# A change to a kernel

A Trainium2 kernel in raw Bass. Each change is traced through the code before it is run; then its result is given, and at the end why.

## The inputs

The reference program's inputs, by name, type and shape:

~~~text
x: float32 [16, 256, 128]
ctx_1024: float32 [16, 64, 128]
L0_xattn_Wq: float32 [128, 128]
L0_xattn_bq: float32 [128]
L0_xattn_Wk: float32 [128, 128]
L0_xattn_bk: float32 [128]
L0_xattn_Wv: float32 [128, 128]
L0_xattn_bv: float32 [128]
L0_xattn_Wo: float32 [128, 128]
L0_xattn_bo: float32 [128]
L0_ffn_Wr: float32 [128, 8]
L0_ffn_br: float32 [8]
L0_ffn_W1: float32 [8, 128, 512]
L0_ffn_b1: float32 [8, 512]
L0_ffn_W2: float32 [8, 512, 128]
L0_ffn_b2: float32 [8, 128]
~~~

## The kernel

This version passes the check below. Parts that the changes do not touch are left out, as marked.

~~~python
import numpy as np
import concourse.bass as bass
from concourse import mybir
from contextlib import ExitStack
F32 = mybir.dt.float32
F32R = mybir.dt.float32r
U32 = mybir.dt.uint32
ALU = mybir.AluOpType
ACT = mybir.ActivationFunctionType
AX_X = mybir.AxisListType.X
P = 128
HEADS = 16
SLOTS = 4
EPS = 1e-5
_WIDTHS = [("ident", P), ("wq_t", P), ("wk_t", P), ("wr", 8), ("bq_col", 1), ("bk_col", 1), ("head_mask", SLOTS),
           ("half_mask", 2), ("max_rows", 2), ("v_fill", 32), ("wv_t", P), ("wo_t", P),
# ... lines 17 to 23 left out
FIRST_W = COL["wv_t"][0]
def xattn_moe_kernel(nc, x, ctx_t, consts, experts, out):
    B, TOK, D = x.shape
    KEYS = ctx_t.shape[2]
    QT = TOK // P
    HD = D // HEADS
# ... lines 30 to 32 left out
    HALF = P // 2
    GROUPS = 4
    PAIRS = HEADS // 2
    SCALE = 1.0 / float(np.sqrt(np.float32(HD)))
    assert D == P and QT == 2 and 2 * KEYS == P and HD == 8 and SLOTS == 4 and B == 16
    with ExitStack() as ctx:
        def sb(name, shape, dt=F32):
            return ctx.enter_context(nc.sbuf_tensor(name, shape, dt))
        def psum(name):
            return ctx.enter_context(nc.psum_tensor(name, [P, 2, TOK], F32))
        def sem(name):
            return ctx.enter_context(nc.semaphore(name))
        cst = sb("cst", [P, CONST_W])
        ctx_sb = sb("ctx_sb", [P, B, KEYS])
        x_sb = sb("x_sb", [P, B, QT, D])
# ... lines 48 to 52 left out
        mv1 = sb("mv1", [P, B, QT, 2])
        rstd1 = sb("rstd1", [P, B, QT, 1])
        ve1 = sb("ve1", [P, B, QT, 1])
        nm1 = sb("nm1", [P, B, QT, 1])
        shift1 = sb("shift1", [P, B, QT, 1])
# ... lines 58 to 61 left out
        xn1 = sb("xn1", [P, B, QT, D])
# ... lines 63 to 65 left out
        k_parts = sb("k_parts", [P, 2, B * KEYS], F32R)
        k_stack = sb("k_stack", [P, SLOTS, B * KEYS])
        k_all = sb("k_all", [P, SLOTS, B * KEYS], F32R)
        k_diag = sb("k_diag", [P, SLOTS, B, 2, KEYS], F32R)
        v_all = sb("v_all", [P, B, PAIRS, 2 * HD, 2])
        negmax = sb("negmax", [P, 2, QT, HEADS])
        negmax_t = sb("negmax_t", [HEADS, 2, TOK], F32R)
        probs_t = sb("probs_t", [P, PAIRS, TOK])
# ... lines 74 to 92 left out
        bank_a, bank_b, bank_c, bank_d, bank_e, bank_f, bank_g, bank_q = [psum(f"bank_{k}") for k in "abcdefgq"]
        MAX_BANK = [bank_a, bank_b, bank_c, bank_d]
        SCORE_BANK = [bank_e, bank_f, bank_a, bank_b]
        UP_BANK = [bank_c, bank_d]
        def const(name):
            a, b = COL[name]
            return cst[:, a:b]
        def const_col(name, k):
            a = COL[name][0] + k
            return cst[:, a:a + 1]
        def b1_of(par, c):
            return ew[:, par, F + c:F + c + 1]
        def w2_of(par, c):
            return ew[:, par, F + FC + c * D:F + FC + (c + 1) * D]
        def b2_of(par):
            return ew[:, par, F + FC + F:EW]
# ... lines 109 to 124 stand in the diff
        down_in = [sem(f"down_in{k}") for k in range(2)]
        y_out = [sem(f"y_out{k}") for k in range(2)]
        numer_in = sem("numer_in")
        denom_in = sem("denom_in")
        qzero_done = sem("qzero_done")
        klo_done = sem("klo_done")
# ... lines 131 to 137 stand in the diff
        max_done = sem("max_done")
        qlo_done = sem("qlo_done")
        inv_done = sem("inv_done")
        x1_done = sem("x1_done")
        st2_raw = sem("st2_raw")
        st2_done = sem("st2_done")
        route_done = sem("route_done")
        top_done = sem("top_done")
        id_done = sem("id_done")
        y_done = sem("y_done")
# ... lines 148 to 154 stand in the diff
        maxt_done = sem("maxt_done")
        hid_done = sem("hid_done")
        exp_done = sem("exp_done")
        heads_out = sem("heads_out")
        xn2t_done = sem("xn2t_done")
        k_proj = sem("k_proj")
        v_proj = sem("v_proj")
        bv_proj = sem("bv_proj")
# ... lines 163 to 177 left out
        kdiag_done = sem("kdiag_done")
        vfill_done = sem("vfill_done")
        ve1_done = sem("ve1_done")
        rstd1_done = sem("rstd1_done")
        ve2_done = sem("ve2_done")
        rstd2_done = sem("rstd2_done")
        xn2_done = sem("xn2_done")
        attn_done = sem("attn_done")
        xbo_done = sem("xbo_done")
        x1b2_done = sem("x1b2_done")
# ... lines 188 to 195 stand in the diff
            def load_x(k):
# ... lines 197 to 218 stand in the diff
                    sp.wait_ge(qzero_done, 1)
                if n >= 2:
                    sp.wait_ge(s_done, GROUPS * (n - 1))
# ... lines 222 to 227 stand in the diff
            def stack_max(n):
                par = n % 2
                sp.wait_ge(maxt_done, n + 1)
                if n >= 2:
                    sp.wait_ge(s_done, GROUPS * (n - 1))
                sp.dma_start(q_stack[3::32, par].bitcast(F32), negmax_t[:, par, :].bitcast(F32)
                             ).then_inc(max_in[par], 16)
            def split_heads(n):
                sp.wait_ge(heads_out, n + 1)
                if n >= 1:
                    sp.wait_ge(inv_done, n)
                sp.dma_start(denom[:], heads_sb[1::2]).then_inc(denom_in, 16)
                if n >= 1:
                    sp.wait_ge(attn_done, n)
                sp.dma_start(numer[:], heads_sb[0::2]).then_inc(numer_in, 16)
            def load_expert(n):
                par = n % 2
                sp.wait_ge(id_done, n + 1)
                if n >= 2:
                    sp.wait_ge(down_done, n - 1)
                    sp.wait_ge(x1b2_done, n - 1)
                e = sp.value_load(expert_id[0:1, par, 0:1], min_val=0, max_val=NE - 1)
                for a, b, landed in ((0, F + FC, up_in), (F + FC, EW, down_in)):
                    sp.dma_start(ew[:, par, a:b], experts[bass.ds(e, 1), :, a:b].rearrange("o p c -> p (o c)")
                                 ).then_inc(landed[par], 16)
            def store_y(n):
                par = n % 2
                sp.wait_ge(y_done, n + 1)
# ... lines 256 to 261 stand in the diff
                    split_heads(t - 2)
                if live(t - 4):
# ... lines 264 to 278 stand in the diff
        def _(pool):
            nc.gpsimd.memset(minus_half[:], -0.5).then_inc(half_set, 1)
            nc.gpsimd.memset(eps_sb[:], EPS).then_inc(half_set, 1)
            nc.gpsimd.memset(minus_one[:], -1.0).then_inc(half_set, 1)
            nc.gpsimd.memset(k_stack[:, :, 4 * KEYS:], 0.0).then_inc(kzero_pool, 1)
            def scale1(a, b):
                group = slice(a, b)
                def like(c):
                    return c[:].unsqueeze(1).unsqueeze(3).to_broadcast([P, b - a, QT, 1])
                pool.wait_ge(st1_done, b)
                nc.gpsimd.tensor_tensor(ve1[:, group], mv1[:, group, :, 1:2], like(eps_sb), ALU.add
                                        ).then_inc(ve1_done, b - a)
                pool.wait_ge(ve1_done, b)
                nc.gpsimd.tensor_tensor(rstd1[:, group], ve1[:, group], like(minus_half), ALU.pow
                                        ).then_inc(rstd1_done, b - a)
                if a >= ON_DVE:
                    nc.gpsimd.tensor_tensor(nm1[:, group], mv1[:, group, :, 0:1], like(minus_one), ALU.mult
                                            ).then_inc(nm1_done, b - a)
                    pool.wait_ge(nm1_done, b - ON_DVE)
                    pool.wait_ge(rstd1_done, b)
                    nc.gpsimd.tensor_tensor(shift1[:, group], nm1[:, group], rstd1[:, group], ALU.mult
                                            ).then_inc(shift1_done, b - a)
            def norm2(n):
                par = n % 2
                pool.wait_ge(st2_done, n + 1)
                nc.gpsimd.tensor_tensor(ve2[:, par], mv2[:, par, :, 1:2], eps_sb[:].unsqueeze(2), ALU.add
                                        ).then_inc(ve2_done, 1)
                pool.wait_ge(ve2_done, n + 1)
                nc.gpsimd.tensor_tensor(rstd2[:, par], ve2[:, par], minus_half[:].unsqueeze(2), ALU.pow
                                        ).then_inc(rstd2_done, 1)
                pool.wait_ge(rstd2_done, n + 1)
                if n >= 2:
                    pool.wait_ge(tr2_done, n - 1)
# ... lines 312 to 327 stand in the diff
                    pool.wait_ge(bo_done, 1)
                if n >= 2:
                    pool.wait_ge(x1_done, n - 1)
                nc.gpsimd.tensor_tensor(x_bo[:, n % 2], x_sb[:, n],
                                        bo_all[:].unsqueeze(1).to_broadcast([P, QT, D]), ALU.add
                                        ).then_inc(xbo_done, 1)
            def normalise_heads(n):
                pool.wait_ge(inv_done, n + 1)
                pool.wait_ge(numer_in, 16 * (n + 1))
                if n >= 1:
                    pool.wait_ge(o_proj, n)
                nc.gpsimd.tensor_tensor(attn_t[:], numer[:], inv_sum[:], ALU.mult).then_inc(attn_done, 1)
            def add_b2(n):
                par = n % 2
                pool.wait_ge(down_in[par], 16 * (n // 2 + 1))
                if n >= 1:
                    pool.wait_ge(y_done, n)
                nc.gpsimd.tensor_tensor(x1_b2[:], x1[:, par], b2_of(par).unsqueeze(1).to_broadcast([P, QT, D]),
# ... lines 346 to 404 stand in the diff
                    nc.scalar.activation(xn1[:, n, q, :], x_sb[:, n, q, :], ACT.Identity, bias=shift1[:, n, q, :],
                                         scale=rstd1[:, n, q, :]).then_inc(xn1_act, 1)
            def high_q(n):
                par = n % 2
                act.wait_ge(q_proj, n + 1)
                if n >= 2:
                    act.wait_ge(qstack_in[par], 48 * (n // 2))
                    act.wait_ge(smax_done, n - 1)
                nc.scalar.activation(q_parts[:, par, 0, :], bank_q[:, 1, :], ACT.Identity,
                                     bias=const("bq_col")).then_inc(qhi_done, 1)
            def exp_group(n, g):
                act.wait_ge(s_done, GROUPS * n + g + 1)
                if g == 0 and n >= 1:
                    act.wait_ge(pv_done, n)
                nc.scalar.activation(probs_t[:, 2 * g:2 * g + 2, :], SCORE_BANK[g][:], ACT.Exp,
                                     scale=SCALE).then_inc(exp_done, 1)
            def copy_heads(n):
# ... lines 422 to 425 left out
                nc.scalar.copy(heads_sb[:], bank_g[:]).then_inc(heads_out, 1)
            def xn2_transposed(n):
# ... lines 428 to 432 left out
                nc.scalar.activation(xn2_t[:, par, :], bank_f[:, 0, :], ACT.Identity,
                                     accum_out=tok_sum[:, par:par + 1]).then_inc(xn2t_done, 1)
            def max_transposed(n):
                par = n % 2
                act.wait_ge(tmax_done, n + 1)
                if n >= 2:
                    act.wait_ge(max_in[par], 16 * (n // 2))
                nc.scalar.copy(negmax_t[:, par, :], bank_f[0:HEADS, 0, :]).then_inc(maxt_done, 1)
            def xn1_transposed(n):
                act.wait_ge(tr1_done, n + 1)
                if n >= 1:
                    act.wait_ge(q_proj, n)
                nc.scalar.copy(xn1_t[:], bank_e[:, 0, :]).then_inc(xn1t_done, 1)
            def relu(n, half):
                par = n % 2
                if half == 0:
                    act.wait_ge(up_in[par], 16 * (n // 2 + 1))
                    if n >= 1:
                        act.wait_ge(down_done, n)
                for c in (2 * half, 2 * half + 1):
                    act.wait_ge(up_done, 2 * n + half + 1)
                    nc.scalar.activation(hid_t[:, c, :], UP_BANK[half][:, c % 2, :], ACT.Relu,
                                         bias=b1_of(par, c)).then_inc(hid_done, 1)
# ... lines 456 to 494 stand in the diff
        def _(pe):
# ... lines 496 to 516 stand in the diff
                pe.wait_ge(cst_in[1], 16)
                nc.tensor.matmul(bank_f[:, 0, 0:P], const("bv_rep"), const("wo_t"), start=True, stop=True
                                 ).then_inc(bv_proj, 1)
# ... lines 520 to 527 stand in the diff
                    pe.wait_ge(exp_done, GROUPS * (n - 1))
                if n >= 6:
                    pe.wait_ge(hid_done, 4 * (n - 5))
                for q in range(QT):
                    for tile in range(4):
                        rows = slice(32 * tile, 32 * (tile + 1))
                        mm = nc.tensor.matmul(MAX_BANK[tile][:, q, :], q_parts[rows, par, 0, q * P:(q + 1) * P],
                                              k_all[rows, :, n * KEYS:(n + 1) * KEYS], start=True, stop=True,
                                              tile_position=(32 * tile, 0))
                mm.then_inc(smax_done, 1)
            def heads_product(n):
                if live(n - 4):
                    pe.wait_ge(y_done, n - 3)
                elif live(n - 2):
# ... lines 542 to 549 stand in the diff
                    mm = nc.tensor.matmul(bank_g[32 * tile:32 * (tile + 1), a, :],
                                          v_all[:, n, c].rearrange("p r k -> p (r k)"), probs_t[:, c, :],
                                          start=True, stop=True, tile_position=(0, 32 * tile))
                mm.then_inc(pv_done, 1)
            def logits(n):
                par = n % 2
                pe.wait_ge(xn2t_done, n + 1)
                if live(n + 4):
                    pe.wait_ge(qlo_done, n + 5)
                if n >= 1:
                    pe.wait_ge(route_done, n)
                nc.tensor.matmul(bank_q[0:1, 0, 0:NE], tok_sum[:, par:par + 1], const("wr"),
                                 start=True, stop=True).then_inc(logit_done, 1)
            def scores_t(n):
# ... lines 564 to 571 stand in the diff
                        pe.wait_ge(xn2t_done, n - 2)
                    if shalf == 1 and live(n + 1):
                        pe.wait_ge(max_done, 4 * (n + 1) + 2)
                    for low in range(2):
                        for i in range(2):
                            rows = slice(HALF * i, HALF * (i + 1))
                            slot = 2 * shalf + low
                            mm = nc.tensor.matmul(SCORE_BANK[2 * shalf + i][:, low, :],
                                                  k_diag[rows, slot, n].rearrange("p h k -> p (h k)"),
                                                  q_stack[rows, par, slot, :], start=True, stop=True)
                            if low == 1:
                                mm.then_inc(s_done, 1)
            def project_o(n):
                pe.wait_ge(attn_done, n + 1)
                if live(n + 1):
                    pe.wait_ge(heads_out, n + 2)
                elif live(n - 3):
                    pe.wait_ge(y_done, n - 2)
                for q in range(QT):
                    mm = nc.tensor.matmul(bank_g[:, 0, q * P:(q + 1) * P], attn_t[:, q * P:(q + 1) * P],
                                          const("wo_t"), start=True, stop=True)
                mm.then_inc(o_proj, 1)
            def project_q(n):
# ... lines 595 to 602 stand in the diff
                par = n % 2
# ... lines 604 to 611 stand in the diff
            def up(n, half):
                par = n % 2
                if half == 0:
                    pe.wait_ge(up_in[par], 16 * (n // 2 + 1))
                if live(n + 5):
                    pe.wait_ge(max_done, 4 * (n + 5) + 3 + half)
                elif n >= 1:
                    pe.wait_ge(hid_done, 4 * (n - 1) + 2 * half + 2)
                for c in (2 * half, 2 * half + 1):
                    mm = nc.tensor.matmul(UP_BANK[half][:, c % 2, :], ew[:, par, c * P:(c + 1) * P],
                                          xn2_t[:, par, :], start=True, stop=True)
                mm.then_inc(up_done, 1)
            def transpose1(n):
                if n < ON_DVE:
                    pe.wait_ge(xn1_dve, QT * (n + 1))
                else:
                    pe.wait_ge(xn1_act, QT * (n + 1 - ON_DVE))
                if live(n - 3):
                    pe.wait_ge(exp_done, GROUPS * (n - 3) + 1)
                if n >= 1:
                    pe.wait_ge(xn1t_done, n)
                for q in range(QT):
                    mm = nc.tensor.transpose(bank_e[:, 0, q * P:(q + 1) * P], xn1[:, n, q, :], ident)
                mm.then_inc(tr1_done, 1)
            def down(n, half):
                par = n % 2
                if half == 0:
                    pe.wait_ge(down_in[par], 16 * (n // 2 + 1))
                    if live(n + 2):
                        pe.wait_ge(x1_done, n + 3)
                    elif n >= 1:
                        pe.wait_ge(y_done, n)
                pe.wait_ge(hid_done, 4 * n + 2 * half + 2)
                for c in (2 * half, 2 * half + 1):
                    for q in range(QT):
                        mm = nc.tensor.matmul(bank_g[:, 0, q * P:(q + 1) * P], hid_t[:, c, q * P:(q + 1) * P],
                                              w2_of(par, c), start=(c == 0 and q == 0), stop=(c == FC - 1),
                                              skip_group_check=True)
                if half == 1:
                    mm.then_inc(down_done, 1)
            def transpose2(n):
                par = n % 2
                pe.wait_ge(xn2_done, QT * (n + 1))
                if live(n + 3):
                    pe.wait_ge(maxt_done, n + 4)
                elif live(n + 2):
                    pe.wait_ge(exp_done, GROUPS * (n + 2) + 2)
                else:
                    pe.wait_ge(xn2t_done, n)
                for q in range(QT):
# ... lines 662 to 693 stand in the diff
                    down(t - 5, 0)
                    down(t - 5, 1)
                if live(t - 3):
                    transpose2(t - 3)
        @block.vector
        def _(dve):
# ... lines 700 to 726 stand in the diff
            def normalise_x(n):
                dve.wait_ge(rstd1_done, n + 1)
                for q in range(QT):
                    nc.vector.tensor_scalar(xn1[:, n, q, :], x_sb[:, n, q, :], mv1[:, n, q, 0:1],
                                            rstd1[:, n, q, :], ALU.subtract, ALU.mult).then_inc(xn1_dve, 1)
            def add_y(n):
                par = n % 2
# ... lines 734 to 737 left out
                nc.vector.tensor_tensor(y_sb[:, par], bank_g[:, 0, :].rearrange("p (q d) -> p q d", q=QT),
                                        x1_b2[:], ALU.add).then_inc(y_done, 1)
            def reduce_max(n, tiles):
# ... lines 741 to 745 left out
                for tile in tiles:
                    nc.vector.tensor_reduce(negmax[:, par, :, SLOTS * tile:SLOTS * (tile + 1)],
                                            MAX_BANK[tile][:].rearrange("p q (s k) -> p q s k", k=KEYS),
                                            AX_X, ALU.max, negate=True).then_inc(max_done, 1)
            def route_logits(n):
# ... lines 751 to 753 left out
                nc.vector.scalar_tensor_tensor(out=route[:], in0=bank_q[0:1, 0, 0:NE], scalar=1.0 / TOK,
                                               in1=const("br_row")[0:1], op0=ALU.mult, op1=ALU.add
                                               ).then_inc(route_done, 1)
            def route_best(n):
                dve.wait_ge(route_done, n + 1)
# ... lines 759 to 763 left out
            def add_x1(n):
# ... lines 765 to 769 left out
                nc.vector.tensor_tensor(x1[:, par], bank_g[:, 0, :].rearrange("p (q d) -> p q d", q=QT),
                                        x_bo[:, par], ALU.add).then_inc(x1_done, 1)
            def stats2_of(n):
                par = n % 2
                dve.wait_ge(x1_done, n + 1)
                for q in range(QT):
                    st = nc.vector.bn_stats(stats2[:, par, q, :], x1[:, par, q, :])
                st.then_inc(st2_raw, 1)
# ... lines 778 to 780 left out
                for q in range(QT):
                    st = nc.vector.bn_aggr(mv2[:, par, q, :], stats2[:, par, q, :])
                st.then_inc(st2_done, 1)
            def stats1_of(n):
# ... lines 785 to 788 left out
                for q in range(QT):
                    st = nc.vector.bn_stats(stats1[:, par, q, :], x_sb[:, n, q, :])
                st.then_inc(st1_raw, 1)
                dve.wait_ge(st1_raw, n + 1)
                for q in range(QT):
                    st = nc.vector.bn_aggr(mv1[:, n, q, :], stats1[:, par, q, :])
                st.then_inc(st1_done, 1)
            def low_q(n):
                par = n % 2
                dve.wait_ge(qhi_done, n + 1)
                if n >= 2:
                    dve.wait_ge(qstack_in[par], 48 * (n // 2))
                nc.vector.scalar_tensor_tensor(
                    out=q_parts[:, par, 1, :], in0=bank_q[:, 1, :], scalar=const("bq_col"),
                    in1=q_parts[:, par, 0, :].bitcast(F32), op0=ALU.add, op1=ALU.subtract
                ).then_inc(qlo_done, 1)
            def invert_sums(n):
                dve.wait_ge(denom_in, 16 * (n + 1))
                if n >= 1:
                    dve.wait_ge(attn_done, n)
# ... lines 809 to 816 stand in the diff
                if live(t):
                    reduce_max(t, (0, 1))
                if live(t - 4):
                    route_logits(t - 4)
                if live(t):
# ... lines 822 to 848 stand in the diff
def kernel(**inputs):
    import concourse.bacc as _bacc
    from concourse.bass_utils import run_bass_kernel_spmd as _run
    a = {k: np.asarray(v) for k, v in inputs.items()}
    x, ctx = a["x"], a["ctx_1024"]
    B, TOK, D = x.shape
    KEYS = ctx.shape[1]
    W1, W2 = a["L0_ffn_W1"], a["L0_ffn_W2"]
    NE, _, F = W1.shape
    HD = D // HEADS
    f32 = np.float32
    feature = np.arange(D).reshape(2, 2, SLOTS, HD)
    rows_of = feature.transpose(0, 1, 3, 2).reshape(D)
    by_slot = feature.reshape(2, 2, 2, 2, HD)
# ... lines 863 to 867 left out
    parts["wk_t"][:] = a["L0_xattn_Wk"].T[:, rows_of]
    parts["wv_t"][:] = a["L0_xattn_Wv"].T[:, value_order]
# ... lines 870 to 874 left out
    parts["bk_col"][:, 0] = a["L0_xattn_bk"][rows_of]
    row = np.arange(P)
    h_of, s_of = (row // 32) % 2, row % SLOTS
    parts["head_mask"][:] = s_of[:, None] == np.arange(SLOTS)[None]
    parts["half_mask"][:] = h_of[:, None] == np.arange(2)[None]
    parts["max_rows"][:] = (h_of[:, None] == np.arange(2)[None]) & ((row % 32) == 3)[:, None]
    by_key = (row // KEYS)[:, None] == (np.arange(2 * HD) // HD)[None]
    parts["v_fill"][:, 1::2] = by_key
# ... lines 883 to 890 left out
    arrays = {"x": x, "ctx_t": ctx.transpose(0, 2, 1), "consts": consts, "experts": experts}
# ... lines 892 to 901 left out
~~~

## The check

Each version is built for the chip and then run in the instruction-level simulator with its race detector on. The run must end, and the outputs must be finite and agree with the reference within bounds. A version can fail by a data race, a semaphore race, a deadlock, NaN or inf, wrong values, a read of memory that it has not written, or a refusal by the build. The simulator fills memory that was never written with NaN and refuses most reads of bytes that still belong to an earlier tile.

## Change 1, to the kernel above

~~~diff
--- before.py
+++ after.py
@@ -109,16 +109,19 @@
         def flat(bank):
             return bank.rearrange("p a t -> p (a t)")
         XLOADS = [0, 1, 2, 4, 10, B]
-        KPIECES = [(0, 4), (4, 12), (12, B)]
-        KGROUPS = [(0, 4), (4, 10), (10, B)]
-        STATS_AT = {-3: (0,), -2: (1,), -1: (2,), 0: (3, 4), **{t: (t + 4,) for t in range(1, B - 4)}}
-        SCALE_AT = {-3: ((0, 1),), -2: ((1, 2),), -1: ((2, 3),), 0: ((3, 4),), **{t: ((t + 3, t + 4),) for t in range(1, B - 3)}}
-        XN_AT = {t: (t + 2,) for t in range(B - 2)}
+        PIECE = 4
+        CLOADS = [0, 4, 8, B]
+        STATS_AT = {-3: (0, 1), -1: (2,), 0: (3,), 1: (4,), 2: (5,), 3: (6, 7), 4: (8, 9),
+                    **{t: (t + 5,) for t in range(5, B - 5)}}
+        SCALE_AT = {-3: ((0, 1), (1, 2)), -1: ((2, 3),), 0: ((3, 4),), 1: ((4, 5),), 2: ((5, 6),), 3: ((6, 7),), 4: ((7, 9),),
+                    **{t: ((t + 4, t + 5),) for t in range(5, B - 4)}}
+        XN_AT = {0: (2,), 1: (3,), 2: (4,), 3: (5,), 4: (6,), 5: (7, 8), **{t: (t + 3,) for t in range(6, B - 3)}}
+        RAMP = 4
         ON_DVE = 2
         x_in = [sem(f"x_in{k}") for k in range(len(XLOADS) - 1)]
         cst_in = [sem(f"cst_in{k}") for k in range(2)]
-        ctx_in = [sem(f"ctx_in{k}") for k in range(2)]
-        kstack_in = [sem(f"kstack_in{k}") for k in range(2)]
+        ctx_in = [sem(f"ctx_in{k}") for k in range(len(CLOADS) - 1)]
+        kstack_in = [sem(f"kstack_in{k}") for k in range(B // PIECE)]
         qstack_in = [sem(f"qstack_in{k}") for k in range(2)]
         max_in = [sem(f"max_in{k}") for k in range(2)]
         up_in = [sem(f"up_in{k}") for k in range(2)]
@@ -131,7 +134,6 @@
         kall_dve = sem("kall_dve")
         kzero_dve = sem("kzero_dve")
         xn1_dve = sem("xn1_dve")
-        v_dve = sem("v_dve")
         bo_done = sem("bo_done")
         st1_raw = sem("st1_raw")
         st1_done = sem("st1_done")
@@ -148,7 +150,6 @@
         khi_done = sem("khi_done")
         kall_act = sem("kall_act")
         v_act = sem("v_act")
-        kdiag_act = sem("kdiag_act")
         xn1_act = sem("xn1_act")
         xn1t_done = sem("xn1t_done")
         qhi_done = sem("qhi_done")
@@ -188,8 +189,8 @@
         STEPS = range(-3, B + 6)
         def live(n):
             return 0 <= n < B
-        def group_of(n):
-            return 0 if n < 4 else 1 if n < 10 else 2
+        def cols_of(c):
+            return slice(c * PIECE * KEYS, (c + 1) * PIECE * KEYS)
         block = ctx.enter_context(nc.Block())
         @block.sync
         def _(sp):
@@ -197,22 +198,22 @@
                 a, b = XLOADS[k], XLOADS[k + 1]
                 sp.dma_start(x_sb[:, a:b], x[a:b].rearrange("b (p q) d -> p b q d", q=QT)).then_inc(x_in[k], 16)
             load_x(0)
-            sp.dma_start(ctx_sb[:, 0:4], ctx_t[0:4].rearrange("b p k -> p b k")).then_inc(ctx_in[0], 16)
+            sp.dma_start(ctx_sb[:, 0:CLOADS[1]], ctx_t[0:CLOADS[1]].rearrange("b p k -> p b k")).then_inc(ctx_in[0], 16)
             load_x(1)
             load_x(2)
-            def stack_k(part, a, b, pieces):
-                cols = slice(a * KEYS, b * KEYS)
-                if part == 0:
+            def stack_k(c):
+                cols = cols_of(c)
+                if c == 0:
                     sp.wait_ge(kzero_dve, 1)
                 else:
                     sp.wait_ge(kzero_pool, 1)
-                sp.wait_ge(khi_done, pieces)
+                sp.wait_ge(khi_done, c + 1)
                 for row in range(2):
                     sp.dma_start(k_stack[row::4, :, cols], k_parts[:, 0, cols].bitcast(F32)
-                                 ).then_inc(kstack_in[part], 16)
-                sp.wait_ge(klo_done, pieces)
-                sp.dma_start(k_stack[2::4, :, cols], k_parts[:, 1, cols].bitcast(F32)).then_inc(kstack_in[part], 16)
-            def stack_q(n):
+                                 ).then_inc(kstack_in[c], 16)
+                sp.wait_ge(klo_done, c + 1)
+                sp.dma_start(k_stack[2::4, :, cols], k_parts[:, 1, cols].bitcast(F32)).then_inc(kstack_in[c], 16)
+            def stack_q_high(n):
                 par = n % 2
                 sp.wait_ge(qhi_done, n + 1)
                 if n == 0:
@@ -222,6 +223,8 @@
                 for row in (0, 2):
                     sp.dma_start(q_stack[row::4, par].bitcast(F32), q_parts[:, par, 0, :].bitcast(F32)
                                  ).then_inc(qstack_in[par], 16)
+            def stack_q_low(n):
+                par = n % 2
                 sp.wait_ge(qlo_done, n + 1)
                 sp.dma_start(q_stack[1::4, par].bitcast(F32), q_parts[:, par, 1, :].bitcast(F32)
                              ).then_inc(qstack_in[par], 16)
@@ -256,6 +259,8 @@
                 sp.dma_start(out[n:n + 1].rearrange("b (p q) d -> p (b q d)", q=QT),
                              y_sb[:, par].rearrange("p q d -> p (q d)")).then_inc(y_out[par], 16)
             for t in STEPS:
+                if live(t + 1) and t < RAMP:
+                    stack_q_high(t + 1)
                 if live(t - 6):
                     store_y(t - 6)
                 if live(t - 2):
@@ -264,15 +269,21 @@
                     load_expert(t - 4)
                 if live(t):
                     stack_max(t)
+                if live(t + 1) and t >= RAMP:
+                    stack_q_high(t + 1)
                 if live(t + 1):
-                    stack_q(t + 1)
+                    stack_q_low(t + 1)
                 if t == -2:
-                    stack_k(0, 0, 4, 1)
-                if t == -1:
+                    stack_k(0)
+                if t == 0:
                     load_x(3)
-                if t == 0:
-                    stack_k(1, 4, B, len(KPIECES))
+                if t == 1:
+                    stack_k(1)
                     load_x(4)
+                if t == 3:
+                    stack_k(2)
+                if t == 6:
+                    stack_k(3)
             for par in range(2):
                 sp.wait_ge(y_out[par], 16 * (B // 2))
         @block.gpsimd
@@ -312,16 +323,16 @@
                 for q in range(QT):
                     nc.gpsimd.tensor_scalar(xn2[:, par, q, :], x1[:, par, q, :], mv2[:, par, q, 0:1],
                                             rstd2[:, par, q, :], ALU.subtract, ALU.mult).then_inc(xn2_done, 1)
-            def diag_k(group, h):
-                a, b = KGROUPS[group]
-                pool.wait_ge(kstack_in[min(group, 1)], 16 * 3)
-                nc.gpsimd.tensor_scalar(k_diag[:, :, a:b, h, :],
-                                        k_stack[:, :, a * KEYS:b * KEYS].rearrange("p s (b k) -> p s b k", k=KEYS),
+            def diag_k(c, h):
+                some = slice(PIECE * c, PIECE * (c + 1))
+                pool.wait_ge(kstack_in[c], 16 * 3)
+                nc.gpsimd.tensor_scalar(k_diag[:, :, some, h, :],
+                                        k_stack[:, :, cols_of(c)].rearrange("p s (b k) -> p s b k", k=KEYS),
                                         const_col("half_mask", h), const_col("max_rows", h), ALU.mult, ALU.add
                                         ).then_inc(kdiag_done, 1)
-            def fill_v(half):
-                mine = v_all[:, 8 * half:8 * (half + 1)].rearrange("p b c r k -> p (b c) (r k)")
-                nc.gpsimd.tensor_copy(mine, const("v_fill").unsqueeze(1).to_broadcast([P, 8 * PAIRS, 32])
+            def fill_v(c):
+                mine = v_all[:, PIECE * c:PIECE * (c + 1)].rearrange("p b c r k -> p (b c) (r k)")
+                nc.gpsimd.tensor_copy(mine, const("v_fill").unsqueeze(1).to_broadcast([P, PIECE * PAIRS, 32])
                                       ).then_inc(vfill_done, 1)
             def add_bo(n):
                 if n == 0:
@@ -346,59 +357,53 @@
                                         ALU.add).then_inc(x1b2_done, 1)
             pool.wait_ge(half_set, 3)
             for t in STEPS:
+                if t == 0:
+                    diag_k(0, 0)
+                    diag_k(0, 1)
                 if live(t - 3):
+                    normalise_heads(t - 3)
                     add_bo(t - 3)
-                    normalise_heads(t - 3)
                 if live(t - 5):
                     add_b2(t - 5)
                 if live(t - 3):
                     norm2(t - 3)
                 for a, b in SCALE_AT.get(t, ()):
                     scale1(a, b)
-                if t == -1:
+                if t == -3:
                     pool.wait_ge(cst_in[0], 16)
                     fill_v(0)
-                if t == 0:
-                    diag_k(0, 0)
-                    fill_v(1)
-                if t == 1:
-                    diag_k(1, 0)
-                    diag_k(1, 1)
-                if t == 2:
-                    diag_k(2, 0)
-                    diag_k(2, 1)
+                if t in (0, 1, 2):
+                    fill_v(t + 1)
+                if t in (2, 5, 8):
+                    diag_k((t + 1) // 3, 0)
+                if t in (2, 6, 9):
+                    diag_k(max(t // 3, 1), 1)
         @block.scalar
         def _(act):
             act.dma_start(cst[:, 0:FIRST_W], consts[:, 0:FIRST_W]).then_inc(cst_in[0], 16)
-            act.dma_start(ctx_sb[:, 4:], ctx_t[4:].rearrange("b p k -> p b k")).then_inc(ctx_in[1], 16)
             act.dma_start(cst[:, FIRST_W:], consts[:, FIRST_W:]).then_inc(cst_in[1], 16)
+            for k in (1, 2):
+                some = slice(CLOADS[k], CLOADS[k + 1])
+                act.dma_start(ctx_sb[:, some], ctx_t[some].rearrange("b p k -> p b k")).then_inc(ctx_in[k], 16)
             act.wait_ge(half_set, 1)
             nc.scalar.activation(table_in[:], minus_half[:], ACT.Exp)
             def high_k(c):
-                a, b = KPIECES[c]
                 act.wait_ge(k_proj, c + 1)
-                nc.scalar.activation(k_parts[:, 0, a * KEYS:b * KEYS], flat(bank_g)[:, 0:(b - a) * KEYS], ACT.Identity,
-                                     bias=const("bk_col")).then_inc(khi_done, 1)
-            def place_k(group):
-                a, b = KGROUPS[group]
-                cols = slice(a * KEYS, b * KEYS)
-                act.wait_ge(khi_done, (1, 3, 3)[group])
-                nc.scalar.activation(k_all[:, 3, cols], k_parts[:, 0, cols].bitcast(F32), ACT.Copy,
-                                     scale=const_col("head_mask", 3)).then_inc(kall_act, 1)
-            def v_of(half, h):
-                act.wait_ge(v_proj, half + 1)
-                act.wait_ge(vfill_done, half + 1)
-                rows = slice(HALF * h, HALF * (h + 1))
-                mine = v_all[rows, 8 * half:8 * (half + 1)].rearrange("p b c r k -> p (b c) r k")
-                nc.scalar.copy(mine[:, :, HD * h:HD * (h + 1), 0],
-                               flat(bank_g)[rows].rearrange("p (c d) -> p c d", d=HD)).then_inc(v_act, 1)
-            def diag_k():
-                a, b = KGROUPS[0]
-                act.wait_ge(kstack_in[0], 16 * 3)
-                nc.scalar.activation(k_diag[:, :, a:b, 1, :],
-                                     k_stack[:, :, a * KEYS:b * KEYS].rearrange("p s (b k) -> p s b k", k=KEYS),
-                                     ACT.Identity, scale=const_col("half_mask", 1), bias=const_col("max_rows", 1)
-                                     ).then_inc(kdiag_act, 1)
+                nc.scalar.activation(k_parts[:, 0, cols_of(c)], bank_g[:, 1, :], ACT.Identity, bias=const("bk_col")
+                                     ).then_inc(khi_done, 1)
+            def place_k(c, slots):
+                act.wait_ge(khi_done, c + 1)
+                for m in slots:
+                    nc.scalar.activation(k_all[:, m, cols_of(c)], k_parts[:, 0, cols_of(c)].bitcast(F32), ACT.Copy,
+                                         scale=const_col("head_mask", m)).then_inc(kall_act, 1)
+            def v_of(c):
+                act.wait_ge(v_proj, c + 1)
+                act.wait_ge(vfill_done, c + 1)
+                for h in range(2):
+                    rows = slice(HALF * h, HALF * (h + 1))
+                    mine = v_all[rows, PIECE * c:PIECE * (c + 1)].rearrange("p b c r k -> p (b c) r k")
+                    nc.scalar.copy(mine[:, :, HD * h:HD * (h + 1), 0],
+                                   bank_g[rows, 0, :].rearrange("p (c d) -> p c d", d=HD)).then_inc(v_act, 1)
             def normalise_x(n):
                 act.wait_ge(shift1_done, n + 1 - ON_DVE)
                 for q in range(QT):
@@ -456,39 +461,38 @@
             for t in STEPS:
                 if t == -2:
                     high_k(0)
+                    place_k(0, (3,))
                 if live(t - 2):
                     copy_heads(t - 2)
+                if live(t + 1) and t < RAMP:
+                    high_q(t + 1)
+                if t in (0, 1):
+                    v_of(t)
+                    high_k(t + 1)
+                if live(t) and t < RAMP:
+                    max_transposed(t)
                 if live(t - 1):
                     for g in range(GROUPS):
                         exp_group(t - 1, g)
-                if live(t + 1):
+                if live(t + 1) and t >= RAMP:
                     high_q(t + 1)
-                if t == -1:
-                    high_k(1)
-                if live(t):
+                if live(t) and t >= RAMP:
                     max_transposed(t)
-                if t == 0:
-                    high_k(2)
-                    diag_k()
+                if t in (2, 3):
+                    v_of(t)
+                if t == 2:
+                    high_k(3)
                 if live(t - 5):
                     relu(t - 5, 0)
                     relu(t - 5, 1)
-                if live(t + 2):
-                    if t < 0:
-                        xn1_transposed(t + 2)
-                if t == -2:
-                    place_k(0)
-                if t == 1:
-                    v_of(1, 0)
-                    v_of(1, 1)
-                if t == 2:
-                    place_k(1)
-                if t == 4:
-                    place_k(2)
                 for n in XN_AT.get(t, ()):
                     normalise_x(n)
-                if live(t + 2) and t >= 0:
+                if live(t + 2):
                     xn1_transposed(t + 2)
+                if t in (2, 5, 8):
+                    place_k((t + 1) // 3, (0, 1))
+                if t in (2, 6, 9):
+                    place_k(max(t // 3, 1), (2, 3))
                 if live(t - 3):
                     xn2_transposed(t - 3)
         @block.tensor
@@ -496,21 +500,22 @@
             ident = const("ident")
             pe.wait_ge(cst_in[0], 16)
             def project_k(c):
-                a, b = KPIECES[c]
-                pe.wait_ge(ctx_in[min(c, 1)], 16)
+                pe.wait_ge(ctx_in[min(c, 2)], 16)
+                nc.tensor.matmul(bank_g[:, 1, :], const("wk_t"), ctx_sb[:, PIECE * c:PIECE * (c + 1)],
+                                 start=True, stop=True).then_inc(k_proj, 1)
+            def project_v(c):
+                if c < 2:
+                    pe.wait_ge(klo_done, c + 1)
+                else:
+                    pe.wait_ge(heads_out, c - 1)
+                if c == 3:
+                    pe.wait_ge(x1_done, 1)
                 if c >= 1:
-                    pe.wait_ge(klo_done, c)
-                nc.tensor.matmul(flat(bank_g)[:, 0:(b - a) * KEYS], const("wk_t"), ctx_sb[:, a:b],
-                                 start=True, stop=True).then_inc(k_proj, 1)
-            def project_v(half):
-                if half == 0:
-                    pe.wait_ge(klo_done, len(KPIECES))
-                else:
-                    pe.wait_ge(v_dve, 2)
-                for k in range(8):
+                    pe.wait_ge(v_act, 2 * c)
+                for k in range(PIECE):
                     for h in range(2):
-                        mm = nc.tensor.matmul(flat(bank_g)[HALF * h:HALF * (h + 1), k * HALF:(k + 1) * HALF],
-                                              ctx_sb[:, 8 * half + k, :], const("wv_t")[:, HALF * h:HALF * (h + 1)],
+                        mm = nc.tensor.matmul(bank_g[HALF * h:HALF * (h + 1), 0, k * HALF:(k + 1) * HALF],
+                                              ctx_sb[:, PIECE * c + k, :], const("wv_t")[:, HALF * h:HALF * (h + 1)],
                                               start=True, stop=True, tile_position=(0, HALF * h))
                 mm.then_inc(v_proj, 1)
             def project_bv():
@@ -520,8 +525,8 @@
             def scores_for_max(n):
                 par = n % 2
                 pe.wait_ge(qhi_done, n + 1)
-                pe.wait_ge(kall_dve, group_of(n) + 1)
-                pe.wait_ge(kall_act, group_of(n) + 1)
+                pe.wait_ge(kall_dve, 1)
+                pe.wait_ge(kall_act, 4 * (n // PIECE) + 1)
                 if n >= 1:
                     pe.wait_ge(max_done, 4 * n)
                 if n >= 2:
@@ -542,8 +547,9 @@
                     pe.wait_ge(x1_done, n - 1)
                 if n >= 1:
                     pe.wait_ge(heads_out, n)
-                if n == 0:
-                    pe.wait_ge(v_act, 2)
+                if n < 3:
+                    pe.wait_ge(v_act, 2 * (n + 2))
+                    pe.wait_ge(klo_done, min(n + 3, B // PIECE))
                 pe.wait_ge(exp_done, GROUPS * (n + 1))
                 for c in range(PAIRS):
                     tile, a = c % 4, c // 4
@@ -564,8 +570,9 @@
                 par = n % 2
                 pe.wait_ge(qstack_in[par], 48 * (n // 2 + 1))
                 pe.wait_ge(max_in[par], 16 * (n // 2 + 1))
-                pe.wait_ge(kdiag_done, (1, 3, 5)[group_of(n)])
-                pe.wait_ge(kdiag_act, 1)
+                pe.wait_ge(kdiag_done, 2 * (n // PIECE + 1))
+                if n + 1 < RAMP:
+                    pe.wait_ge(maxt_done, n + 2)
                 pe.wait_ge(xn1t_done, min(n + 3, B))
                 for shalf in range(2):
                     if shalf == 0 and n >= 3:
@@ -595,8 +602,6 @@
                 pe.wait_ge(xn1t_done, n + 1)
                 if n >= 1:
                     pe.wait_ge(qlo_done, n)
-                if live(n - 5):
-                    pe.wait_ge(route_done, n - 4)
                 nc.tensor.matmul(bank_q[:, 1, :], const("wq_t"), xn1_t[:], start=True, stop=True
                                  ).then_inc(q_proj, 1)
             def transpose_max(n):
@@ -604,8 +609,10 @@
                 pe.wait_ge(max_done, 4 * (n + 1))
                 if n == 0:
                     pe.wait_ge(bo_done, 1)
-                if n >= 1:
+                if n >= RAMP:
                     pe.wait_ge(exp_done, GROUPS * (n - 1) + 2)
+                elif n >= 2:
+                    pe.wait_ge(exp_done, GROUPS * (n - 2) + 2)
                 for q in range(QT):
                     mm = nc.tensor.transpose(bank_f[0:HEADS, 0, q * P:(q + 1) * P], negmax[:, par, q, :], ident)
                 mm.then_inc(tmax_done, 1)
@@ -662,32 +669,38 @@
                     mm = nc.tensor.transpose(bank_f[:, 0, q * P:(q + 1) * P], xn2[:, par, q, :], ident)
                 mm.then_inc(tr2_done, 1)
             for t in STEPS:
+                if t == -2:
+                    project_k(0)
                 if live(t):
                     scores_for_max(t)
                 if live(t - 2):
                     heads_product(t - 2)
+                if live(t + 1) and t < RAMP:
+                    project_q(t + 1)
+                if t == -1:
+                    project_bv()
+                if t in (0, 1):
+                    project_v(t)
+                    project_k(t + 1)
+                if live(t) and t < RAMP:
+                    transpose_max(t)
                 if live(t - 4):
                     logits(t - 4)
                 if live(t - 1):
                     scores_t(t - 1)
                 if live(t - 3):
                     project_o(t - 3)
-                if live(t + 1):
+                if t in (2, 3):
+                    project_v(t)
+                if t == 2:
+                    project_k(3)
+                if live(t + 1) and t >= RAMP:
                     project_q(t + 1)
-                if t == -2:
-                    project_k(0)
-                if t == 0:
-                    project_k(2)
-                if live(t):
+                if live(t) and t >= RAMP:
                     transpose_max(t)
                 if live(t - 5):
                     up(t - 5, 0)
                     up(t - 5, 1)
-                if t == -1:
-                    project_k(1)
-                    project_bv()
-                if t in (0, 1):
-                    project_v(t)
                 if live(t + 2):
                     transpose1(t + 2)
                 if live(t - 5):
@@ -700,27 +713,17 @@
             nc.vector.memset(k_stack[:, :, 0:4 * KEYS], 0.0).then_inc(kzero_dve, 1)
             nc.vector.memset(q_stack[:].bitcast(F32), 0.0).then_inc(qzero_done, 1)
             def low_k(c):
-                b0, b1 = KPIECES[c]
-                cols = slice(b0 * KEYS, b1 * KEYS)
+                cols = cols_of(c)
                 dve.wait_ge(khi_done, c + 1)
                 nc.vector.scalar_tensor_tensor(
-                    out=k_parts[:, 1, cols], in0=flat(bank_g)[:, 0:(b1 - b0) * KEYS], scalar=const("bk_col"),
+                    out=k_parts[:, 1, cols], in0=bank_g[:, 1, :], scalar=const("bk_col"),
                     in1=k_parts[:, 0, cols].bitcast(F32), op0=ALU.add, op1=ALU.subtract).then_inc(klo_done, 1)
-            def place_k(group):
-                a, b = KGROUPS[group]
-                cols = slice(a * KEYS, b * KEYS)
-                dve.wait_ge(khi_done, (1, 3, 3)[group])
+            def place_k():
+                dve.wait_ge(khi_done, 1)
                 for m in range(3):
-                    st = nc.vector.tensor_scalar(k_all[:, m, cols], k_parts[:, 0, cols].bitcast(F32),
+                    st = nc.vector.tensor_scalar(k_all[:, m, cols_of(0)], k_parts[:, 0, cols_of(0)].bitcast(F32),
                                                  const_col("head_mask", m), None, ALU.mult)
                 st.then_inc(kall_dve, 1)
-            def v_of(half, h):
-                dve.wait_ge(v_proj, half + 1)
-                dve.wait_ge(vfill_done, half + 1)
-                rows = slice(HALF * h, HALF * (h + 1))
-                mine = v_all[rows, 8 * half:8 * (half + 1)].rearrange("p b c r k -> p (b c) r k")
-                nc.vector.tensor_copy(mine[:, :, HD * h:HD * (h + 1), 0],
-                                      flat(bank_g)[rows].rearrange("p (c d) -> p c d", d=HD)).then_inc(v_dve, 1)
             def add_bias_rows():
                 dve.wait_ge(bv_proj, 1)
                 nc.vector.tensor_tensor(bo_all[:], bank_f[:, 0, 0:P], const("bo_row"), ALU.add).then_inc(bo_done, 1)
@@ -809,8 +812,10 @@
                 nc.vector.reciprocal(inv_sum[:], denom[:]).then_inc(inv_done, 1)
             for t in STEPS:
                 if t == -2:
+                    normalise_x(0)
                     dve.wait_ge(cst_in[0], 16)
-                    place_k(0)
+                    place_k()
+                    normalise_x(1)
                     low_k(0)
                 if live(t - 6):
                     add_y(t - 6)
@@ -822,27 +827,21 @@
                     reduce_max(t, (2, 3))
                 if live(t - 4):
                     route_best(t - 4)
+                if live(t + 1) and 0 <= t < RAMP:
+                    low_q(t + 1)
                 if live(t - 3):
                     add_x1(t - 3)
                     stats2_of(t - 3)
-                if live(t + 1):
+                if live(t + 1) and t >= RAMP:
                     low_q(t + 1)
-                if t == -1:
-                    dve.wait_ge(cst_in[1], 16)
-                    low_k(1)
-                    add_bias_rows()
-                if t == 0:
-                    low_k(2)
-                    v_of(0, 0)
-                    v_of(0, 1)
-                if t == 2:
-                    place_k(1)
-                if t == 4:
-                    place_k(2)
+                if t in (0, 1, 2):
+                    low_k(t + 1)
                 for n in STATS_AT.get(t, ()):
                     stats1_of(n)
-                    if n < ON_DVE:
-                        normalise_x(n)
+                if t == -1:
+                    low_q(0)
+                    dve.wait_ge(cst_in[1], 16)
+                    add_bias_rows()
                 if live(t - 2):
                     invert_sums(t - 2)
 _ARGS = ["x", "ctx_t", "consts", "experts"]
~~~

### Trace

1. The diff, in order.
- Tables: `PIECE = 4` and `CLOADS` replace `KPIECES`/`KGROUPS`; `STATS_AT`, `SCALE_AT`, `XN_AT` are retimed; `RAMP = 4`; `ctx_in` has three semaphores and `kstack_in` four; `v_dve` and `kdiag_act` go.
- SP: `stack_k(c)` per piece, `stack_q` split into high and low, loads moved.
- Pool: `diag_k(c, h)`, `fill_v(c)` per piece, `normalise_heads` before `add_bo`.
- ACT: loads split; `high_k` reads `bank_g[:, 1, :]`; `place_k(c, slots)`; `v_of(c)` reads `bank_g[rows, 0, :]`; ramp order.
- PE: `project_k` writes `bank_g[:, 1, :]` and `project_v` writes `bank_g[.., 0, ..]`; waits change in `scores_for_max`, `heads_product`, `scores_t` and `transpose_max`; `project_q` loses its `route_done` wait; ramp order.
- DVE: `low_k` reads `bank_g[:, 1, :]`; `place_k` covers piece 0 only; `v_of` is gone; `low_q` and `normalise_x` move.

2. Do the tables cover 16 batches? Stats: 0,1 | 2 | 3 | 4 | 5 | 6,7 | 8,9, then t=5..10 gives 10..15. Scale: through (7,9) at t=4, then t=5..11 gives 9..15. XN: 2..6 at t=0..4, 7,8 at t=5, then t=6..12 gives 9..15. `transpose1(6)` at t=4 needs xn1 of 6, which ACT writes at t=4 before `xn1_transposed(6)`. Batches 10..15 are requested at SP t=1 and used from t=5. The tables close.

3. K counts. `kall_act` is 1 after t=-2, 5 after t=2, 7 after t=5, 9 after t=6, 11 after t=8, 13 after t=9. `4 * (n // PIECE) + 1` asks 1, 5, 9, 13 at t=0, 4, 8, 12. `kdiag_done` is 2, 4, 6, 8 after t=0, 2, 6, 9; `scores_t` asks 2, 4, 6, 8 at t=1, 5, 9, 13. Each `kstack_in[c]` collects three DMAs and the wait is for the full 48. All are met.

4. Can the start deadlock? At t=-2 DVE runs `normalise_x(0)`, which needs `rstd1_done` 1 from Pool t=-3, then `place_k`, which needs khi 1. ACT's `high_k(0)` needs `project_k(0)`, first on PE at t=-2. PE `transpose1(0)` then needs `xn1_dve` 2, already on its way. At t=-1 `project_q(0)` feeds `high_q(0)`, then `low_q(0)`. No cycle appears.

5. Does `heads_product(0)` at t=2 wait on something behind it? It asks `v_act` 4 and `klo_done` 3. ACT runs `v_of(0)` and `v_of(1)` at t=0 and 1. DVE runs `low_k(0)` at t=-2, `low_k(1)` at t=0 and `low_k(2)` at t=1, whose k comes from `project_k(2)` at PE t=1. Only `low_k(3)` lies behind `low_q(3)` at t=2, and it is asked for at t=3. Closed.

6. Ramp on SP: `stack_q_high(3)` at t=2 waits `s_done` 8, from `scores_t(1)` on PE at t=2. That needs max 1 and q 1, stacked at SP t=1 and earlier, plus `maxt_done` 3, which ACT gives before its exps. At t=3, `s_done` 12 needs max 2, stacked at SP t=2. No cycle is found.

7. `bank_f` in the ramp: `transpose_max(3)` waits exp_done 4*1+2 = 6, so group 1 of batch 1 has been read. `scores_t(2)` then waits `maxt_done` 4 before writing `bank_f` again. At t=4 `scores_t(3)` waits `xn2t_done` 1 and `transpose_max(4)` waits exp_done 14. Ordered.

8. Bytes of `bank_g`. `project_k(1)` at t=0 reuses half 1; klo 1 was waited for by `project_v(0)`. `project_v(1)` waits klo 2 and `v_act` 2. `project_v(2)` waits `heads_out` 1 and `v_act` 4. `project_k(3)` follows klo 3, waited for in `heads_product(0)`. `project_v(3)` waits `heads_out` 2, `x1_done` 1 and `v_act` 6; `heads_product(2)` waits `v_act` 8. No byte is overwritten before its reader finishes.

9. Is the same true of the bank? `psum` allocates `[P, 2, TOK]` in F32; with TOK = 256 that is 2048 bytes per partition, so both halves form one 2 KiB bank. PE at t=0 issues:
`project_v(t)` then `project_k(t + 1)`.
The last matmul of `project_v(0)` raises `v_proj` to 1. `project_k(1)` has one wait, `pe.wait_ge(ctx_in[min(c, 2)], 16)`, a DMA load that says nothing of ACT. It writes `bank_g[:, 1, :]` on all 128 partitions. On `v_proj` 1 and `vfill_done` 1, ACT runs `nc.scalar.copy(... bank_g[rows, 0, :] ...)` for partitions 0..63 and then 64..127.

10. Does anything order them? PE next waits for `v_act` in `project_v(1)`, at t=1, after the write. Between `project_v(0)` and `project_k(1)` PE has no wait on an ACT or DVE result. In the other direction, `high_k(1)` comes after `v_of(0)` on ACT, so ACT does not hold its copy back for `k_proj` 2. The pair is unordered and starts off nearly the same event. The Trainium skill's PSUM page says a TensorE write and a ScalarE read in one bank and quadrant at once is a collision even at disjoint columns, and that the hardware does not stall. Here all four quadrants coincide.

11. Other trips: at t=1, `project_k(2)` against `v_of(1)`, the same. At t=2, `project_k(3)` against `v_of(2)`; PE's `heads_out` 1 wait precedes `project_v(2)`, so it does not cover that copy. At t=3 no k product follows. The old `project_k(c)` waited klo for the previous piece, and old `project_v(0)` waited klo for all pieces, so this pairing is new.

12. The removed `route_done` wait. Half 0 of `bank_q` holds logits, half 1 holds q. At t=4, PE runs `logits(0)`, `scores_t(3)`, `project_o(1)`, `project_q(5)`. DVE reads `bank_q[0:1, 0, 0:NE]` in `route_logits(0)`. The PE waits in between include max_done 4*4+2 = 18, incremented just before `route_logits(0)` on DVE. The attn, heads and `qlo_done` 5 waits lead back to DVE work of t=3 or to other engines. None proves `route_done` 1. `transpose_max(4)`, which asks max_done 20, stands after `project_q(5)`. This is a second unordered bank pair, in quadrant 0, though intervening matmuls make real overlap less likely.

13. Weighing. Counts, tables, byte reuse and the wait graph close. The first fault is at t=0: `project_k(1)` writes `bank_g` while ACT's `v_of(0)` may read it, on any schedule with no edge between them. The `bank_q` pair comes later. Values would stay right if only bytes were compared, so the doubt is whether the detector judges PSUM by bank. The forecast is a data race by PSUM bank conflict.

Verdict before the run: it fails with a data race (chance of passing: 39 in 100).

### Result

The version failed with a data race.

~~~text
PsumBankConflict: PSUM bank conflict (core 0): Activation READ(bank_g) and the earlier PE WRITE(bank_g) both use PSUM bank 6, partitions 0-31, and nothing orders them: the earlier instruction is PE instruction #25 and engine Activation is only synchronized with PE instructions through #24.
Prior Instruction I-1801 :  PE Matmult wait:S[ctx_in1]>=16 out=[dt.float32@bank_g_set+256:[[512, 128], [1, 256]]] in=[dt.float32@ctx_sb_set+256:[[1024, 128], [1, 256]], dt.float32@cst_set+256:[[954, 128], [1, 128]]] start_tensor_calc=True stop_tensor_calc=True tile_size=(128, 128) tile_position=(0, 0)  update:S[k_proj]++1
Current Instruction I-1113 : ACT TensorCopy wait:S[vfill_done]>=1 out=[dt.float32@v_all_set:[[4096, 64], [32, 32], [2, 8]]] in=[dt.float32@bank_g_set:[[512, 64], [1, 256]]]  update:S[v_act]++1
~~~

## Trying a fix

Steps 9 to 11 found this: PE #25 is `project_k(1)` (`ctx_in1`, `k_proj`), Activation's reader `v_of(0)` (`vfill_done`, `v_act`), bank 6 `bank_g`. `project_k` must await `v_act`. Step 12's `route_done` wait returns; `transpose2(0)` also lacks exp_done 10, because `max_transposed(3)` now precedes batch 2's exps.

~~~diff
--- before.py
+++ after.py
@@ -502,4 +502,6 @@
             def project_k(c):
                 pe.wait_ge(ctx_in[min(c, 2)], 16)
+                if c >= 1:
+                    pe.wait_ge(v_act, 2 * c)
                 nc.tensor.matmul(bank_g[:, 1, :], const("wk_t"), ctx_sb[:, PIECE * c:PIECE * (c + 1)],
                                  start=True, stop=True).then_inc(k_proj, 1)
@@ -603,4 +605,6 @@
                 if n >= 1:
                     pe.wait_ge(qlo_done, n)
+                if live(n - 5):
+                    pe.wait_ge(route_done, n - 4)
                 nc.tensor.matmul(bank_q[:, 1, :], const("wq_t"), xn1_t[:], start=True, stop=True
                                  ).then_inc(q_proj, 1)
@@ -662,5 +666,5 @@
                 if live(n + 3):
                     pe.wait_ge(maxt_done, n + 4)
-                elif live(n + 2):
+                if live(n + 2):
                     pe.wait_ge(exp_done, GROUPS * (n + 2) + 2)
                 else:
~~~

`project_k(1)`, (2) and (3) ask v_act 2, 4 and 6, which `v_of` gives before `high_k` on ACT, so no cycle forms. `route_done` n - 4 needs `logits(n - 5)`, issued earlier on PE. `transpose2(0)` asks exp_done 10, whose scores are already issued; later batches get that wait too, already implied by `maxt_done`. Other pairs hidden behind the first report, or resting on left-out waits, are the main remaining risk. Chance of passing: 84 in 100.

The patched version passed the check.

The pass confirms that the patched version meets the check; it was not run on a chip. The `v_act` wait cures the reported fault and gives up the overlap of `project_k` with `v_of`'s copy. The cause errs in "`transpose2(0)` also lacks exp_done 10": at t=3, `transpose1(5)` already waits for `xn1_act` 8, after batch 2's exps on ACT. That hunk is redundant. The restored `route_done` wait was not tested alone.

## Why change 1 failed

The deciding rule, from the message and the PSUM page alike, is order per bank and partitions, not per byte. Before the change, the K products all preceded the V products, and `project_v(1)` waited for the DVE copies through `v_dve`.

On a chip, overlap raises `PSUM_COLLISION` and can corrupt the copy, so it is a real hazard; not run there.

The trace in hindsight. The forecast before the first run was right. Steps 9 and 10 decided it, and both hold. The result settles the doubt in step 13: between two engines the detector judges PSUM by bank and partitions. Step 11's later pairs were not reported by the failing run; the `v_act` wait in `project_k` orders them too. Step 12's `bank_q` pair is also unreported. The patched version restores `pe.wait_ge(route_done, n - 4)` in `project_q`, so it lacks that gap, but no run tested the pair alone. The place of `route_logits` in the DVE order was printed; its own waits were left out, and the step did not need them.

To carry over. When two engines access the same PSUM bank and the same 32-partition quadrant, in whatever columns, check each such pair, two reads included, for a chain of waits that lets one access complete before the other starts. The chain may run in either direction and through other engines.
